# A change to a kernel

A Trainium2 kernel in raw Bass. Each change is traced through the code before it is run; then its result is given, and at the end why.

## The inputs

From the reference program:

~~~python
kernel_name = 'mk_gnn_resnorm_d2_gnn_r8_f70c3b'
~~~

The reference program's inputs, by name, type and shape:

~~~text
x: float32 [1250, 512]
src: int32 [21250]
dst: int32 [21250]
node_vec1: float32 [1250, 1]
L0_gnn_W1: float32 [512, 1024]
L0_gnn_b1: float32 [1024]
L0_gnn_W2: float32 [1024, 512]
L0_gnn_b2: float32 [512]
L0_gnn_eps: float32 [1]
L1_gnn_f_w1: float32 [64, 16]
L1_gnn_f_b1: float32 [16]
L1_gnn_f_w2: float32 [16, 16]
L1_gnn_f_b2: float32 [16]
L1_gnn_s1_w: float32 [4, 16, 512]
L1_gnn_s1_b: float32 [4, 512]
L1_gnn_b1_w: float32 [4, 16, 512]
L1_gnn_b1_b: float32 [4, 512]
L1_gnn_wq: float32 [4, 512, 512]
L1_gnn_bq: float32 [4, 512]
L1_gnn_wk: float32 [4, 512, 512]
L1_gnn_bk: float32 [4, 512]
L1_gnn_wv: float32 [4, 512, 512]
L1_gnn_bv: float32 [4, 512]
L1_gnn_wo: float32 [4, 512, 512]
L1_gnn_bo: float32 [4, 512]
L1_gnn_s2_w: float32 [4, 16, 512]
L1_gnn_s2_b: float32 [4, 512]
L1_gnn_b2_w: float32 [4, 16, 512]
L1_gnn_b2_b: float32 [4, 512]
L1_gnn_m_w1: float32 [4, 512, 512]
L1_gnn_m_b1: float32 [4, 512]
L1_gnn_m_w2: float32 [4, 512, 512]
L1_gnn_m_b2: float32 [4, 512]
~~~

## The kernel

This version passes the check below. Parts that the changes do not touch are left out, as marked.

~~~python
from contextlib import ExitStack
import numpy as np
import concourse.bass as bass
from concourse import mybir
ALU = mybir.AluOpType
ACT = mybir.ActivationFunctionType
AX = mybir.AxisListType
F32 = mybir.dt.float32
F32R = mybir.dt.float32r
BF16 = mybir.dt.bfloat16
F16 = mybir.dt.float16
I32 = mybir.dt.int32
P = 128
N = 1250
D = 512
# ... lines 16 to 18 left out
H = 4
KD = D // P
NT = -(-N // P)
NP = NT * P
ET = 125
NE = E // ET
# ... lines 25 to 29 left out
BANK = 512
# ... lines 31 to 34 left out
NG = NT // 2
UNITS = [(g, h, s) for g in range(NG) for h in range(H) for s in range(2)]
def rows(t):
    return min(P, N - t * P)
# ... lines 39 to 45 stand in the diff
def l0_jobs():
    jobs = [("XT", t, 0) for t in range(NT)]
    jobs += [("NB", m, g) for g in range(3) for m in range(KD)]
    jobs += [("H", m, g) for g in range(3) for m in range(H1 // P)]
    for job, step in ((("H", 0, 2), "C2"), (("H", 1, 1), "C1")):
        for g in (2, 1, 0):
            jobs = after(jobs, job, (step, g, 0))
    jobs = after(jobs, ("H", 7, 0), ("SIN", 0, 0))
    jobs = after(jobs, ("H", 3, 1), ("EXP", 0, 0))
    return jobs
def turned_and_dense(product, dense, weights):
    jobs = []
    for i in range(NT + 1):
        mine = [(product, i, 0)] if i < NT else []
# ... lines 60 to 88 left out
    for gh in range(2):
# ... lines 90 to 93 left out
class Counts:
    def __init__(self, jobs, before=None):
        self.jobs, self.products, self.before = jobs, [], before
        first = before.next_bank if before else 0
        self.made, self.act_out, self.dve_out, self.bank = {}, {}, {}, {}
        made, act, dve = before.end if before else (0, 0, 0)
        for kind, a, b in jobs:
# ... lines 101 to 121 left out
        self.made, self.act, self.dve, self.block = made, act, dve, block
def gnn_kernel(nc, x_in, src, dst, noise, W1, b1, W2, b2, eps0, f_w1, f_b1, f_w2, f_b2, s1_w, s1_b,
# ... lines 124 to 133 left out
    U = len(UNITS)
    GH = NG * H
# ... lines 136 to 146 left out
    W_IN_BLOCK = {"WO": 3, "M1": 4, "M2": 5, "Q": 6, "K": 7, "V": 8}
# ... lines 148 to 150 left out
        return (6 + KD - 1) * block + W_IN_BLOCK[kind] + 1 + (KD - 1) * (W_IN_BLOCK[kind] >= W_IN_BLOCK["WO"])
    def w_place(kind):
        return (W_IN_BLOCK[kind] + 1) % 2
# ... lines 154 to 159 stand in the diff
        def sb(name, shape, dt=F32):
            return ctx.enter_context(nc.sbuf_tensor(name, shape, dt))
        def sem(name):
# ... lines 163 to 181 stand in the diff
        offset = {}
        for name, size in SLAB:
            offset[name] = base
            base += size
        def at(part, plus, name, shape, dt=F32):
            return nc.alloc_sbuf_tensor_at(name, shape, dt, offset=offset[part] + plus)
        x = at("x", 0, "x", [P, NT, D])
# ... lines 189 to 215 stand in the diff
        x_high = at("w", 0, "x_high", [P, NT, D], F32R)
        x_low = at("x", 0, "x_low", [P, NT, D], F32R)
        mask_out = at("yp", 20480, "mask_out", [P, 2, NP])
        mask_log = at("yp", 30720, "mask_log", [P, 2, NP])
        hidden = at("kh", 0, "hidden", [P, H1 // P, N])
        w1_l0 = at("w", 20480, "w1_l0", [P, KD, H1])
        w2_l0 = at("w", 0, "w2_l0", [P, H1 // P, D])
        x1 = at("v", 0, "x1", [P, NT, D])
        iota_n = at("yp", 0, "iota_n", [P, NP], F16)
# ... lines 225 to 244 left out
        ps = ctx.enter_context(nc.psum_tensor("ps", [P, 8, BANK], F32))
        ps_flat = ps[:].rearrange("p b c -> p (b c)")
        idx_in, x_in_s, small_in, noise_in = sem("idx_in"), sem("x_loaded"), sem("small_in"), sem("noise_in")
        w1_in, w2_in, b2_in = sem("w1_in"), sem("w2_in"), sem("b2_in")
        consts = sem("consts")
# ... lines 250 to 252 left out
        hot_ready, hot_used = sem("hot_ready"), sem("hot_used")
        gap_ready, dst_hot_ready, minus_dst_ready = sem("dst_gap_ready"), sem("dst_hot_ready"), sem("minus_dst_ready")
        counts_out = sem("counts_out")
        cond_dve, cond_act = sem("cond_dve"), sem("cond_act")
        made = sem("product_made")
        act_out, dve_out = sem("copied_by_scalar"), sem("copied_by_vector")
        stat_s, mv_ready, rstd_ready, ve_s, biased = (
            sem("stats_made"), sem("mean_var_ready"), sem("rstd_ready"), sem("ve"), sem("bias_added"))
# ... lines 261 to 267 stand in the diff
        bqk_in, mb1_in, film_in = sem("bq_bk_in"), sem("m_b1_in"), sem("film_in")
        bv_in, bo_in, mb2_in = sem("bv_in"), sem("bo_in"), sem("m_b2_in")
        film_hi, film_ready = sem("film_high"), sem("film_ready")
        q_high, q_ready = sem("q_high"), sem("q_ready")
# ... lines 272 to 284 stand in the diff
            packed = eng.value_load(table[0:1, bass.ds(j, 1)], min_val=0, max_val=2 ** 24 - 1)
            first = eng.snap(packed & (QUADS_AT - 1)).with_bounds(min_val=0, max_val=NE - 1)
            quads = eng.snap((packed >> 8) & (BEFORE_AT // QUADS_AT - 1)).with_bounds(min_val=1, max_val=NE // HOT + 1)
            before = eng.snap(packed >> 14).with_bounds(min_val=0, max_val=NT * (NE // HOT + 1))
            return first, quads, before
        @block.sync
        def _(sp):
            for a, ind in enumerate((src, dst)):
# ... lines 293 to 337 left out
            for t in range(NT):
                sp.wait_ge(l0_ready, t + 1)
                sp.dma_start(x_first[t * P:t * P + rows(t)], x[0:rows(t), t, :]).then_inc(x1_saved, 16)
# ... lines 341 to 346 stand in the diff
                load_mask(0)
# ... lines 348 to 353 stand in the diff
                sp.wait_ge(film_ready, 2 * i + 1)
# ... lines 355 to 366 stand in the diff
                    load_row(1, bo, i + 1, bo_in)
                    load_col(0, bq, i + 1, bqk_in)
                    load_col(1, bk, i + 1, bqk_in)
# ... lines 370 to 373 left out
                if more:
                    sp.wait_ge(made, c.made + wo_m1.made["M1", KD - 1, 2])
                    load_w("Q", wq, i + 1)
                    sp.wait_ge(biased, i * 2 * NT + 2 * NT)
                    sp.wait_ge(h_ready, (i + 1) * 3 * KD)
                    load_row(2, m_b2, i + 1, mb2_in)
# ... lines 380 to 385 stand in the diff
            block_loads(last, False)
            sp.wait_ge(x1_saved, 16 * NT)
            for t in (*range(2, NT), 0, 1):
                if t == 2:
                    sp.wait_ge(summed, L * GH)
# ... lines 391 to 398 left out
        def _(pool):
            nc.gpsimd.memset(ident[:], 0.0).then_inc(consts, 1)
            nc.gpsimd.memset(half[:], -0.5).then_inc(consts, 1)
            nc.gpsimd.memset(edge[:, 0, :], -1.0).then_inc(consts, 1)
            nc.gpsimd.memset(edge[:, 1, :], -1.0).then_inc(consts, 1)
            pool.wait_ge(consts, 4)
            nc.gpsimd.affine_select(out=ident_r[:], in_=ident[:], compare_op=ALU.not_equal, fill=1.0, base=0,
                                    pattern=[[-1, P]], channel_multiplier=1).then_inc(consts, 1)
            nc.gpsimd.iota(iota_n[:], [[1, NP]], base=0, channel_multiplier=0,
                           allow_small_or_imprecise_dtypes=True).then_inc(consts, 1)
# ... lines 409 to 418 stand in the diff
                pool.sem_inc(passed)
                nc.gpsimd.tensor_scalar(ve[0:R, t:t + 1], mv[0:R, t, 1:2], EPS, None, ALU.add).then_inc(ve_s, 1)
                pool.wait_ge(ve_s, n + 1)
                nc.gpsimd.tensor_tensor(rstd[0:R, t:t + 1], ve[0:R, t:t + 1], half[0:R, :], ALU.pow).then_inc(rstd_ready, 1)
            def split_film(n):
                pool.wait_ge(film_in, (n + 1) * 12 * 16)
                pool.sem_inc(passed)
# ... lines 426 to 432 left out
            nc.gpsimd.affine_select(out=film_raw[0:32, 0:D], in_=film_raw[0:32, 0:D], compare_op=ALU.not_equal, fill=1.0,
                                    base=-17, pattern=[[0, D]], channel_multiplier=1).then_inc(padded, 1)
# ... lines 435 to 452 left out
            def add_bias(t, jl, c, row):
                R = rows(t)
                pool.wait_ge(dve_out, c.dve + jl.dve_out["FS", t, 0])
                nc.gpsimd.tensor_tensor(x[0:R, t, :], x[0:R, t, :], row_bias[0:R, row, :], ALU.add).then_inc(biased, 1)
            pool.wait_ge(x1_saved, 16 * NT)
# ... lines 458 to 463 stand in the diff
                nc.gpsimd.tensor_tensor(kh[:, 1, :, tile], q[:, :, tile], kh[:, 0, :, tile].bitcast(F32),
                                        ALU.subtract).then_inc(o_ready, 1)
            def pool_block(c, more):
# ... lines 467 to 472 stand in the diff
                for t in range(NT + 1):
                    if t + 2 < NT:
                        split_head_outputs(t + 2, i)
# ... lines 476 to 479 left out
                if more:
                    pool.wait_ge(made, c.made + wo_m1.made["FB", NT - 1, 0])
                    split_film(2 * i + 2)
                    pool.wait_ge(bo_in, i * 16 + 32)
                    for t in range(NT + 1):
                        if t < NT:
# ... lines 486 to 491 stand in the diff
            for t in (*range(2, NT), 0, 1):
                R = rows(t)
# ... lines 494 to 497 left out
                pool.wait_ge(biased, 2 * L * NT)
                nc.gpsimd.tensor_tensor(x[0:R, t, :], x[0:R, t, :], x1[0:R, t, :], ALU.add).then_inc(added, 1)
# ... lines 500 to 502 left out
        def _(act):
# ... lines 504 to 524 left out
            with act.Fori(0, NT // 2) as jj:
                for place in range(2):
                    j = act.snap(jj * 2 + place)
                    first, quads, before = edge_tiles(act, j)
# ... lines 529 to 557 left out
            def q_part(gh, i, queries_out=None):
                g, h = gh // H, gh % H
                wd = rows(2 * g) + rows(2 * g + 1)
                if gh < 2:
                    act.wait_ge(dve_out, queries_out)
                else:
                    act.wait_ge(scored, i * U + 2 * gh - 2)
                nc.scalar.copy(q_parts[:, gh % 2, 0, 0:wd], q[:, h, g * 2 * P:g * 2 * P + wd]).then_inc(q_high, 1)
            def split_head_outputs(t, i):
                R = rows(t)
                act.wait_ge(head_out, i * GH + (t // 2 + 1) * H)
                nc.scalar.copy(kh[:, 0, :, t * P:t * P + R], q[:, :, t * P:t * P + R]).then_inc(o_high, 1)
            def exp(u, i):
# ... lines 571 to 584 stand in the diff
                        q_part(a, c.block + 1, c.dve + jl.dve_out["Q", KD - 1, 2])
                    elif kind == "W":
# ... lines 587 to 589 left out
                        nc.scalar.copy(w[:, p, 0, :, :], w_raw[:, p, 1, :, :]).then_inc(w_high, 1)
# ... lines 591 to 593 left out
                    elif kind in ON_SCALAR:
                        act.wait_ge(made, c.made + jl.made[kind, a, b])
                        bank = ps[:, jl.bank[kind, a, b], :]
# ... lines 597 to 606 left out
                        else:
# ... lines 608 to 613 left out
                            nc.scalar.activation(relu_out[:, n % 2, 0:cn], bank[:, 0:cn], ACT.Relu,
                                                 bias=col_bias[:, 2, a:a + 1]).then_inc(act_out, 1)
                            act.wait_ge(act_out, c.act + jl.act_out[kind, a, b])
                            nc.scalar.copy(kh[:, 0, a, c0:c0 + cn], relu_out[:, n % 2, 0:cn]).then_inc(h_high, 1)
            def attention(c):
                i = c.block
                for u, (g, h, k) in enumerate(UNITS):
# ... lines 621 to 638 stand in the diff
                        nc.scalar.copy(w[:, p, 0, k, :], w_raw[:, p, 1, k, :]).then_inc(w_high, 1)
            products(qkv0, zero_now, 0)
# ... lines 641 to 648 left out
        def _(dve):
            step = [0]
            def chain(ins):
                step[0] += 1
                ins.then_inc(dv, 1)
                dve.wait_ge(dv, step[0])
# ... lines 655 to 732 left out
            def mask_tile(t):
# ... lines 734 to 738 left out
                nc.vector.tensor_scalar(mask_out[:, t % 2, :], counts[:, t, :], 0.5, NOTHING, ALU.is_lt,
                                        ALU.mult).then_inc(mask_dve, 1)
                dve.wait_ge(mask_dve, 2 * t + 2)
                dve.wait_ge(mask_ln, t + 1)
# ... lines 743 to 755 stand in the diff
                    chain(nc.vector.scalar_tensor_tensor(ph, kk, -part, ph, ALU.mult, ALU.add))
                nc.vector.tensor_scalar(emb[0:32, 0, :], ph, 3.1415925, -3.1415925, ALU.min, ALU.max).then_inc(cond_dve, 1)
                dve.wait_ge(cond_dve, 1)
                chain(nc.vector.scalar_tensor_tensor(kk, emb[0:32, 0, :], -1.0, emb[0:32, 0, :], ALU.mult, ALU.max))
                nc.vector.tensor_scalar(emb[0:32, 1, :], kk, -1.0, float(np.pi / 2), ALU.mult, ALU.add).then_inc(cond_dve, 1)
            def silu():
                dve.wait_ge(dve_out, l0.dve_out["C1", 2, 0])
                dve.sem_inc(cond_dve, 1)
# ... lines 764 to 776 left out
            for kind, a, b in l0.jobs:
# ... lines 778 to 785 left out
                bank = ps[:, l0.bank[kind, a, b], :]
                if kind == "NB":
                    if (a, b) == (0, 0):
                        dve.wait_ge(act_out, l0.act_out["XT", NT - 1, 0])
                    nc.vector.scalar_tensor_tensor(q[:, a, c0:c0 + cn], xT[:, a, c0:c0 + cn], eps1[:, 0:1],
                                                   bank[:, 0:cn], ALU.mult, ALU.add).then_inc(dve_out, 1)
                elif kind == "C1":
                    nc.vector.tensor_scalar(emb[0:16, 0, c0:c0 + cn], bank[0:16, 0:cn], f_bias[:, 0:1], None,
                                            ALU.add).then_inc(dve_out, 1)
                    if a == 2:
                        silu()
                else:
                    nc.vector.tensor_scalar(emb[0:16, 3, c0:c0 + cn], bank[0:16, 0:cn], f_bias[:, 1:2], None,
# ... lines 799 to 811 stand in the diff
                R = rows(t)
                if h == 0:
                    loads = MASK_PLACE.count(MASK_PLACE[t])
# ... lines 815 to 822 stand in the diff
                dve.wait_ge(masked, i * U + u + 1)
                nc.vector.tensor_scalar(small[0:R, u % 2, 1:2], small[0:R, u % 2, 0:1], -1.0, None,
                                        ALU.mult).then_inc(negm_s, 1)
            def head_output(gh, i):
# ... lines 827 to 835 stand in the diff
                    R = rows(a) if kind in ("Y", "N0", "T", "V", "WO", "M2") else P
                    if kind == "W":
# ... lines 838 to 840 left out
                        nc.vector.tensor_tensor(w[:, p, 1, :, :], w_raw[:, p, 1, :, :], w[:, p, 0, :, :].bitcast(F32),
                                                ALU.subtract).then_inc(w_ready, 1)
                        continue
                    if kind == "AV":
                        head_output(GH - 1, c.block)
                        continue
                    if kind == "S0":
                        mask(0, c.block + 1)
                        continue
# ... lines 850 to 856 stand in the diff
                        nc.vector.tensor_scalar(x[0:R, a, :], x[0:R, a, :], mv[0:R, a, 0:1], rstd[0:R, a:a + 1],
                                                ALU.subtract, ALU.mult).then_inc(l0_ready, 1)
                        dve.wait_ge(l0_ready, a + 1)
# ... lines 860 to 866 stand in the diff
                        n = b * KD + a
                        dve.wait_ge(h_high, c.block * 3 * KD + n + 1)
                        nc.vector.tensor_tensor(kh[:, 1, a, c0:c0 + cn], relu_out[:, n % 2, 0:cn],
                                                kh[:, 0, a, c0:c0 + cn].bitcast(F32), ALU.subtract).then_inc(h_ready, 1)
                        continue
                    if kind == "FS":
                        norm_tile(jl, c, before + a if jl is not qkv0 else n0_stats(a), a,
                                  None if jl is qkv0 or a == NT - 1 else before + a + 1)
# ... lines 875 to 880 left out
                    bank = ps[:, jl.bank[kind, a, b], :]
                    mine = c.dve + jl.dve_out[kind, a, b]
# ... lines 883 to 887 left out
                    elif kind == "Q":
# ... lines 889 to 891 left out
                        nc.vector.tensor_scalar(q[:, a, c0:c0 + cn], bank[:, 0:cn], col_bias[:, 0, a:a + 1],
                                                float(P ** -0.5), ALU.add, ALU.mult).then_inc(dve_out, 1)
                    elif kind == "K":
                        c0, cn = GROUPS[b]
                        nc.vector.scalar_tensor_tensor(kh[:, 1, a, c0:c0 + cn], bank[:, 0:cn], col_bias[:, 1, a:a + 1],
                                                       kh[:, 0, a, c0:c0 + cn].bitcast(F32), ALU.add,
                                                       ALU.subtract).then_inc(dve_out, 1)
# ... lines 899 to 906 stand in the diff
                        dve.wait_ge(dve_out, mine)
                        stats(a, y_stats(a))
                    else:
                        second = kind == "M2"
# ... lines 911 to 916 stand in the diff
                        dve.wait_ge(dve_out, mine)
                        stats(a, (2 * c.block + 2 + second) * NT + a)
                        if jl is m2_last and a >= 1:
# ... lines 920 to 925 left out
            def norm_tile(jl, c, n, a, n_next):
# ... lines 927 to 936 left out
                dve.wait_ge(dve_out, c.dve + jl.dve_out["FS", a, 0])
                dve.wait_ge(made, c.made + jl.made["FB", a, 0])
                nc.vector.scalar_tensor_tensor(y[0:R, a % 3, :], y[0:R, a % 3, :], rstd[0:R, a:a + 1],
                                               ps[0:R, jl.bank["FB", a, 0], :], ALU.mult, ALU.add).then_inc(dve_out, 1)
                if n_next is not None:
                    stats_end(a + 1, n_next)
            def attention(c):
# ... lines 944 to 965 stand in the diff
                        nc.vector.tensor_tensor(w[:, p, 1, kk, :], w_raw[:, p, 1, kk, :], w[:, p, 0, kk, :].bitcast(F32),
                                                ALU.subtract).then_inc(w_ready, 1)
# ... lines 968 to 978 left out
        def _(pe):
            mm = nc.tensor.matmul
# ... lines 981 to 992 left out
            for a in range(2):
                nc.tensor.transpose(ps[0:NT, 2 + a, 0:P], span[:, a, :], ident[:])
                mine = nc.tensor.transpose(ps[0:NT, 2 + a, P:NE], span[0:NE - P, 2 + a, :], ident[0:NE - P, 0:NE - P])
# ... lines 996 to 999 left out
            def turn_x(t):
                R = rows(t)
                bank = bank_of(l0, ("XT", t, 0), zero_now)
                for k in range(KD):
                    mine = nc.tensor.transpose(bank[:, k * P:k * P + R], x[0:R, t, k * P:(k + 1) * P], ident[0:R, 0:R])
# ... lines 1005 to 1008 left out
            for a, (value, onto) in enumerate(((0, ident), (1, ident), (1, earlier))):
                mine = mm(ps[0:1, 7, a * NT:(a + 1) * NT], bounds[:, value:value + 1], onto[0:NT, 0:NT], start=True, stop=True)
# ... lines 1011 to 1017 left out
            def count_block(j, place, quads, before):
                pe.wait_ge(counts_out, j + 1)
                def quad(q, first):
                    n = q * HOT
                    for m in range(HOT):
# ... lines 1023 to 1025 left out
                        for i in range(NT):
                            c0 = place * 3 * BANK + i * P
                            mine = mm(ps_flat[:, c0:c0 + P], hot[0:ET, m, i * P:(i + 1) * P], hot[0:ET, m, NP:NP + P],
# ... lines 1029 to 1040 left out
            def neighbour_sums(left, right):
                for kind, a, b in l0.jobs:
                    if kind == "NB":
                        c0, cn = GROUPS[b]
                        bank = bank_of(l0, (kind, a, b), zero_now)
                        for n in range(2):
                            for k in range(NT):
# ... lines 1048 to 1050 left out
                                mine = mm(bank[:, 0:cn], left[n](R, k)[:, a * P:(a + 1) * P], right(counts[0:R, k, c0:c0 + cn]),
# ... lines 1052 to 1059 left out
            for kind, a, b in l0.jobs:
                if kind in STEPS or kind in ("XT", "NB"):
                    continue
                bank = bank_of(l0, (kind, a, b), zero_now)
                if kind == "C1":
# ... lines 1065 to 1067 left out
                    mine = mm(bank[0:16, 0:cn], f_mats[0:64, 0:16], phase[0:64, 0, c0:c0 + cn], start=True, stop=True)
                elif kind == "C2":
                    pe.wait_ge(cond_dve, 4)
                    c0, cn = GROUPS[a]
                    mine = mm(bank[0:16, 0:cn], f_mats[0:16, 16:32], emb[0:16, 2, c0:c0 + cn], start=True, stop=True)
                elif kind == "H":
# ... lines 1074 to 1077 left out
                    for k in range(KD):
                        mine = mm(bank[:, 0:cn], w1_l0[:, k, a * P:(a + 1) * P], q[:, k, c0:c0 + cn],
# ... lines 1080 to 1082 left out
            def three_passes(to, left, right, first=True, final=True):
                for n, (a, b) in enumerate(PARTS):
                    mine = mm(to, left(a), right(b), start=first and n == 0, stop=final and n == 2)
                return mine
            def scores(u, i):
                g, h, k = UNITS[u]
                R = rows(2 * g + k)
                gh = u // 2
                if k == 0:
                    pe.wait_ge(q_ready, i * GH + gh + 1)
                if u >= 1:
                    pe.wait_ge(masked, i * U + u)
                for b, (c0, cn) in enumerate(((0, 512), (512, 512), (1024, 256))):
                    mine = three_passes(ps[0:R, b, 0:cn], lambda n: q_parts[:, gh % 2, n, k * P:k * P + R],
                                        lambda n: kh[:, n, h, c0:c0 + cn])
                mine.then_inc(scored, 1)
# ... lines 1099 to 1111 stand in the diff
                for kind, a, b in jl.jobs:
                    if kind == "AV":
                        for part in range(2):
# ... lines 1115 to 1121 stand in the diff
                    if kind == "WO" and a == 2:
                        pe.wait_ge(head_out, c.block * GH + GH)
                    bank = bank_of(jl, (kind, a, b), c)
                    if kind in ("FS", "FB"):
                        R = rows(a)
                        if a == 0 and kind == "FS":
                            pe.wait_ge(film_ready, norm + 1)
                            if jl is qkv0:
                                pe.wait_ge(cond_dve, 7)
                        c0 = 0 if kind == "FS" else D
                        mine = mm(bank[0:R, :], cond[:, a * P:a * P + R], film[:, c0:c0 + D], start=True, stop=True)
                    elif kind == "Y":
# ... lines 1134 to 1137 left out
                        for k in range(H1 // P):
                            mine = mm(bank[0:R, :], hidden[:, k, a * P:a * P + R], w2_l0[:, k, :], start=(k == 0),
                                      stop=(k == H1 // P - 1))
                    elif kind == "T":
                        R = rows(a)
                        pe.wait_ge(dve_out, c.dve + jl.dve_out["FB", a, 0])
                        for k in range(KD):
                            mine = nc.tensor.transpose(bank[:, k * P:k * P + R], y[0:R, a % 3, k * P:(k + 1) * P],
                                                       ident[0:R, 0:R])
                    elif kind in ("Q", "K", "M1"):
# ... lines 1148 to 1153 left out
                        for k in range(KD):
                            mine = three_passes(bank[:, 0:cn], lambda n: w[:, p, n, k, a * P:(a + 1) * P],
                                                lambda n: yT[:, n, k, c0:c0 + cn], k == 0, k == KD - 1)
                    else:
                        R = rows(a)
                        p = w_place(kind)
                        left = yT if kind == "V" else kh
# ... lines 1161 to 1166 left out
                        for k in range(KD):
                            mine = three_passes(bank[0:R, :], lambda n: left[:, n, k, a * P:a * P + R],
                                                lambda n: w[:, p, n, k, :], k == 0, k == KD - 1)
                    mine.then_inc(made, 1)
            def attention(c):
                i = c.block
                pe.wait_ge(dve_out, c.dve)
                for u, (g, h, k) in enumerate(UNITS):
                    R = rows(2 * g + k)
                    if u + 1 < U:
                        scores(u + 1, i)
# ... lines 1178 to 1194 stand in the diff
                attention(c)
                products(wo_m1, c, 2 * i + 1)
# ... lines 1197 to 1220 left out
~~~

## The check

Each version is built for the chip and then run in the instruction-level simulator with its race detector on. The run must end, and the outputs must be finite and agree with the reference within bounds. A version can fail by a data race, a semaphore race, a deadlock, NaN or inf, wrong values, a read of memory that it has not written, or a refusal by the build. The simulator fills memory that was never written with NaN and refuses most reads of bytes that still belong to an earlier tile.

## Change 1, to the kernel above

~~~diff
--- before.py
+++ after.py
@@ -39,7 +39,8 @@
 ON_SCALAR = ("XT", "H", "M1", "T", "K")
 ON_VECTOR = ("NB", "C1", "C2", "Y", "WO", "FS", "FB", "T", "M2", "Q", "K", "V")
 STEPS = ("W", "OS", "QP", "N0", "SIN", "EXP", "AV", "S0")
-MASK_PLACE = (0, 1, 2, 3, 4, 0, 2, 3, 4, 0)
+MASK_PLACE = (0, 1, 2, 3, 0, 2, 3, 0, 2, 3)
+HALVES = (range(0, NT // 2), range(NT // 2, NT))
 def after(jobs, job, step):
     n = jobs.index(job) + 1
     return jobs[:n] + [step] + jobs[n:]
@@ -154,6 +155,8 @@
     def w_loads(kind, block):
         c = W_IN_BLOCK[kind]
         return 3 * block + ((c + 1) // 2 if c % 2 else c // 2 + 1)
+    x_spill = nc.dram_tensor("x_spill", (NT * P, D), F32, kind="Internal").ap()
+    rec_dram = nc.dram_tensor("rec_dram", (2, 2 * P), F32, kind="Internal").ap()
     x_first = nc.dram_tensor("x_first", (NT * P, D), F32, kind="Internal").ap()
     mask_dram = nc.dram_tensor("mask_dram", (NT, P, NP), F32, kind="Internal").ap()
     with ExitStack() as ctx:
@@ -163,19 +166,21 @@
             return ctx.enter_context(nc.semaphore(name))
         ident_r = sb("ident", [P, P], F32R)
         ident = ident_r[:].bitcast(F32)
-        rep = sb("rep", [P, P])
+        freq = sb("freq", [32, 2])
         stat6 = sb("stat6", [P, NT, 6])
         mv = sb("mv", [P, NT, 2])
         rstd = sb("rstd", [P, NT])
         ve = sb("ve", [P, NT])
         half = sb("half", [P, 1])
+        minus_one = sb("minus_one", [P, 1])
         small = sb("small", [P, 2, 4])
+        rec = sb("rec", [P, 2, 2])
         eps1 = sb("eps1", [P, 1])
         table = sb("table", [1, NT + 1], I32)
         col_bias = sb("col_bias", [P, 3, KD])
         l0_bias = sb("l0_bias", [P, H1 // P])
         f_bias = sb("f_bias", [16, 2])
-        SLAB = [("x", 20480), ("cond", 5024), ("q", 20480), ("kh", 40960), ("v", 20480), ("yp", 40960), ("q_parts", 4096), ("s_first", 5120),
+        SLAB = [("x", 20480), ("v_low", 5120), ("cond", 5024), ("q", 20480), ("kh", 40960), ("v", 20480), ("yp", 40960), ("q_parts", 4096),
                 ("w", 32768), ("y", 6144), ("film", 4096), ("film_raw", 4096), ("row_bias", 6144)]
         base = -(-nc.sbuf_base // 32) * 32
         sb("slab", [P, sum(n for _, n in SLAB) // 4 + 8])
@@ -189,27 +194,38 @@
         cond = at("cond", 0, "cond", [96, N], F32R)
         q = at("q", 0, "q", [P, KD, N])
         kh = at("kh", 0, "kh", [P, 2, KD, NP], F32R)
-        v = at("v", 0, "v", [P, NT, D])
+        v = at("v", 0, "v", [P, NT, D], F32R)
+        v_low = at("x", 5120, "v_low", [P, NT, D], F32R)
+        v_sum = at("x", 5120, "v_sum", [P, NT, D])
         yT = at("yp", 0, "yT", [P, 2, KD, NP], F32R)
-        pT = at("yp", 0, "pT", [P, 2, NT + 1, 2 * P])
+        pT = at("yp", 0, "pT", [P, 2, NT + NT // 2, 2 * P], F32R)
         masks = [at("y", 0, "mask_y", [P, NP]), at("w", 0, "mask_w", [P, NP])] + [
-            at("yp", 22528 + 5120 * n, f"mask_{n}", [P, NP]) for n in range(3)]
+            at("yp", 30720 + 5120 * n, f"mask_{n}", [P, NP]) for n in range(2)]
         q_parts = at("q_parts", 0, "q_parts", [P, 2, 2, 2 * P], F32R)
         w = at("w", 0, "w", [P, 2, 2, KD, D], F32R)
         w_raw = at("w", 0, "w_raw", [P, 2, 2, KD, D])
         s = at("w", 16384, "s", [P, 2 * NP + 8])
-        masked_s = at("w", 26656, "masked_s", [P, NP])
-        s_first = at("s_first", 0, "s_first", [P, NP])
+        masked_s = at("w", 16384, "masked_s", [P, 2, NP])
+        s_first = at("x", 0, "s_first", [P, NP])
+        rep = at("row_bias", 0, "rep", [P, 2, 2 * P])
         def s_of(u):
             n = u % 2
             return s[0:rows(n + 2 * UNITS[u][0]), n * NP:(n + 1) * NP] if u else s_first[:]
         def masked_of(u):
-            return masked_s[0:rows(u % 2 + 2 * UNITS[u][0]), :] if u else s_first[:]
+            n = u % 2
+            return masked_s[0:rows(n + 2 * UNITS[u][0]), n, :] if u else s_first[:]
+        def turn_bank(half, R):
+            return ps_flat[:, (3 + 2 * half) * BANK:(3 + 2 * half) * BANK + NT // 2 * P].rearrange("p (t r) -> p t r", r=P)[:, :, 0:R]
+        def sums(gh, wd):
+            return ps[:, 7, gh % 2 * 2 * P:gh % 2 * 2 * P + wd]
+        def turned_places(gh, half):
+            first = HALVES[half][0]
+            return slice(first + half * (gh % 2) * (NT // 2), first + half * (gh % 2) * (NT // 2) + NT // 2)
         y = at("y", 0, "y", [P, 3, D])
         film = at("film", 0, "film", [96, 2 * D], F32R)
         film_raw = at("film_raw", 0, "film_raw_t", [96, 2 * D])
         row_bias = at("row_bias", 0, "row_bias_t", [P, 3, D])
-        relu_out = v[:, 0:2, :]
+        relu_out = at("v", 0, "relu_out", [P, 2, D])
         counts = at("kh", 0, "counts", [P, NT, NP])
         phase = at("yp", 20480, "phase", [64, 2, N])
         xT = at("q", 0, "xT", [P, KD, N])
@@ -261,7 +277,7 @@
         x_high_done, x_split, x_whole = sem("x_high"), sem("x_split"), sem("x_whole_again")
         l0_twice, l0_ready = sem("x_twice"), sem("l0_normed")
         mask_ln, mask_dve, mask_ready, mask_saved = sem("mask_ln"), sem("mask_dve"), sem("mask_ready"), [sem(f"mask_saved_{n}") for n in range(2)]
-        mask_in = [sem(f"mask_in_{n}") for n in range(5)]
+        mask_in = [sem(f"mask_in_{n}") for n in range(4)]
         padded, tails_clear = sem("padding_cleared"), sem("tails_clear")
         w_in = [sem("w_in_first"), sem("w_in_second")]
         w_high, w_ready = sem("w_high"), sem("w_ready")
@@ -272,13 +288,15 @@
         o_high, o_ready = sem("o_high"), sem("o_ready")
         h_high, h_ready = sem("h_high"), sem("h_ready")
         scored, masked, negm_s, exp_done = sem("scored"), sem("masked"), sem("neg_max"), sem("exp_done")
-        den_s, rep_ready = sem("denominator"), sem("reciprocal_spread")
-        turned, pT_out, summed, head_out = sem("turned"), sem("weights_out"), sem("summed"), sem("head_out")
+        den_s, rec_ready, rec_saved, rep_in = sem("denominator"), sem("reciprocal"), sem("reciprocal_saved"), sem("reciprocal_spread")
+        v_high, v_ready = sem("v_high"), sem("v_ready")
+        x_spilled, x_back = sem("x_spilled"), [sem(f"x_back_{t}") for t in range(NT)]
+        turned, p_high, p_ready, summed, head_out = sem("turned"), sem("weights_high"), sem("weights_ready"), sem("summed"), sem("head_out")
         x1_saved, x1_in, x1_late, added, y_out, out_s = sem("x1_saved"), sem("x1_in"), sem("x1_late"), sem("x1_added"), sem("y_out"), sem("out_written")
         passed = sem("passed_waits")
         block = ctx.enter_context(nc.Block())
         EXACT = 4096
-        CONSTS = 11
+        CONSTS = 12
         QUADS_AT, BEFORE_AT = 2 ** 8, 2 ** 14
         TILES_DONE = 13
         def edge_tiles(eng, j):
@@ -341,6 +359,12 @@
             load_w("K", wk, 0)
             def load_mask(t):
                 sp.dma_start(masks[MASK_PLACE[t]][:], mask_dram[t]).then_inc(mask_in[MASK_PLACE[t]], 16)
+            def spill_x(i):
+                for t in range(NT):
+                    sp.wait_ge(biased, i * 2 * NT + t + 1)
+                    sp.dma_start(x_spill[t * P:t * P + rows(t)], x[0:rows(t), t, :]).then_inc(x_spilled, 16)
+            def reload_x(t):
+                sp.dma_start(x[0:rows(t), t, :], x_spill[t * P:t * P + rows(t)]).then_inc(x_back[t], 16)
             def attention_loads(jl, c, i):
                 sp.wait_ge(made, c.made + jl.made["Q", KD - 1, 2])
                 load_w("V", wv, i)
@@ -348,6 +372,7 @@
                 sp.wait_ge(made, c.made + jl.made["K", KD - 1, 2])
                 load_w("WO", wo, i)
                 load_mask(1)
+            spill_x(0)
             attention_loads(qkv0, zero_now, 0)
             def block_loads(c, more):
                 i = c.block
@@ -355,12 +380,19 @@
                 load_film(i, s2_w, s2_b, b2_w, b2_b)
                 sp.wait_ge(made, c.made)
                 for t in range(2, NT):
-                    if t >= 5:
+                    if t == 4:
+                        sp.wait_ge(turned, i * U + 1)
+                        reload_x(0)
+                        reload_x(1)
+                    if t >= 4:
                         old = max(n for n in range(t) if MASK_PLACE[n] == MASK_PLACE[t])
                         sp.wait_ge(masked, i * U + UNITS.index((old // 2, H - 1, old % 2)) + 1)
                     load_mask(t)
                 sp.wait_ge(turned, i * U + U)
                 load_w("M1", m_w1, i)
+                sp.wait_ge(head_out, i * GH + GH)
+                for t in range(2, NT):
+                    reload_x(t)
                 if more:
                     sp.wait_ge(biased, i * 2 * NT + NT)
                     load_row(0, bv, i + 1, bv_in)
@@ -380,6 +412,7 @@
                     load_col(2, m_b1, i + 1, mb1_in)
                     sp.wait_ge(made, c.made + m2_qkv.made["M2", NT - 1, 0])
                     load_w("K", wk, i + 1)
+                    spill_x(i + 1)
                     attention_loads(m2_qkv, c, i + 1)
             with sp.Fori(0, L - 1) as i:
                 block_loads(now(i, sp), True)
@@ -409,10 +442,11 @@
             nc.gpsimd.iota(tl_i32[:], [[1, NE]], base=0, channel_multiplier=0).then_inc(consts, 1)
             nc.gpsimd.iota(edge_of_i[:], [[P, 2]], base=0, channel_multiplier=P).then_inc(consts, 1)
             nc.gpsimd.memset(earlier[:], 1.0).then_inc(consts, 1)
-            pool.wait_ge(consts, CONSTS - 2)
+            pool.wait_ge(consts, CONSTS - 3)
             nc.gpsimd.affine_select(out=earlier[:], in_=earlier[:], compare_op=ALU.is_gt, fill=0.0, base=0,
                                     pattern=[[1, NT]], channel_multiplier=-1).then_inc(consts, 1)
-            nc.gpsimd.iota(rep[0:32, 0:1].bitcast(I32), [[0, 1]], base=1, channel_multiplier=1).then_inc(consts, 1)
+            nc.gpsimd.memset(minus_one[:], -1.0).then_inc(consts, 1)
+            nc.gpsimd.iota(freq[:, 0:1].bitcast(I32), [[0, 1]], base=1, channel_multiplier=1).then_inc(consts, 1)
             def rstd_of(t, n):
                 R = rows(t)
                 pool.wait_ge(mv_ready, n + 1)
@@ -458,6 +492,41 @@
             pool.wait_ge(bo_in, 16)
             for t in range(NT):
                 add_bias(t, qkv0, zero_now, 1)
+            def q_part(gh, i):
+                g, h = gh // H, gh % H
+                wd = rows(2 * g) + rows(2 * g + 1)
+                pool.wait_ge(q_high, i * GH + gh + 1)
+                nc.gpsimd.tensor_tensor(q_parts[:, gh % 2, 1, 0:wd], q[:, h, g * 2 * P:g * 2 * P + wd],
+                                        q_parts[:, gh % 2, 0, 0:wd].bitcast(F32), ALU.subtract).then_inc(q_ready, 1)
+            def reciprocals(gh, i):
+                g = gh // H
+                for k in range(2):
+                    R = rows(2 * g + k)
+                    pool.wait_ge(exp_done, i * U + 2 * gh + k + 1)
+                    pool.sem_inc(passed)
+                    nc.gpsimd.tensor_scalar(small[0:R, k, 3:4], small[0:R, k, 2:3], 0.5, None, ALU.max).then_inc(den_s, 1)
+                    pool.wait_ge(den_s, i * U + 2 * gh + k + 1)
+                    nc.gpsimd.tensor_tensor(rec[0:R, gh % 2, k:k + 1], small[0:R, k, 3:4], minus_one[0:R, :],
+                                            ALU.pow).then_inc(rec_ready, 1)
+                    pool.wait_ge(rec_ready, i * U + 2 * gh + k + 1)
+                    pool.sem_inc(passed)
+                    nc.gpsimd.dma_start(rec_dram[gh % 2, k * P:k * P + R].rearrange("(p o) -> p o", o=1),
+                                        rec[0:R, gh % 2, k:k + 1]).then_inc(rec_saved, 16)
+            def spread_reciprocals(gh, i):
+                g = gh // H
+                wd = rows(2 * g) + rows(2 * g + 1)
+                pool.wait_ge(rec_saved, (i * GH + gh + 1) * 32)
+                pool.sem_inc(passed)
+                if gh >= 2:
+                    pool.wait_ge(head_out, i * GH + gh - 1)
+                pool.sem_inc(passed)
+                nc.gpsimd.dma_start(rep[:, gh % 2, 0:wd], rec_dram[gh % 2:gh % 2 + 1, 0:wd].broadcast_to([P, wd])).then_inc(rep_in, 16)
+            def pool_attention(i):
+                for gh in range(GH):
+                    reciprocals(gh, i)
+                    if gh + 2 < GH:
+                        q_part(gh + 2, i)
+                    spread_reciprocals(gh, i)
             def split_head_outputs(t, i):
                 tile = slice(t * P, t * P + rows(t))
                 pool.wait_ge(o_high, i * NT + t + 1)
@@ -467,6 +536,7 @@
                 i = c.block
                 pool.wait_ge(made, c.made)
                 split_film(2 * i + 1)
+                pool_attention(i)
                 pool.wait_ge(mb2_in, i * 16 + 16)
                 split_head_outputs(0, i)
                 split_head_outputs(1, i)
@@ -486,6 +556,10 @@
                             rstd_of(t, (2 * i + 3) * NT + t)
                         if t >= 1:
                             add_bias(t - 1, m2_qkv, c, 1)
+                    for gh in range(2):
+                        q_part(gh, i + 1)
+            for gh in range(2):
+                q_part(gh, 0)
             with pool.Fori(0, L - 1) as i:
                 pool_block(now(i, pool), True)
             pool_block(last, False)
@@ -571,14 +645,17 @@
                 g, h, k = UNITS[u]
                 R = rows(2 * g + k)
                 act.wait_ge(negm_s, i * U + u + 1)
-                if u >= 3:
-                    act.wait_ge(turned, i * U + u - 1)
+                if u >= 2:
+                    act.wait_ge(rec_ready, i * U + u - 1)
                 act.sem_inc(passed)
                 to = s_first[:] if u == 0 else s[0:R, bass.ds(p_place + (u % 2) * NP, NP)]
                 nc.scalar.activation(to, masked_of(u), ACT.Exp, bias=small[0:R, u % 2, 1:2],
                                      accum_out=small[0:R, u % 2, 2:3]).then_inc(exp_done, 1)
             def products(jl, c, norm):
                 for kind, a, b in jl.jobs:
+                    if kind == "V":
+                        act.wait_ge(dve_out, c.dve + jl.dve_out[kind, a, b])
+                        nc.scalar.copy(v[0:rows(a), a, :], v_sum[0:rows(a), a, :]).then_inc(v_high, 1)
                     if kind == "S0":
                         exp(0, c.block + 1)
                     if kind == "QP":
@@ -621,18 +698,16 @@
                     gh = u // 2
                     if k == 1 and gh + 2 < GH:
                         q_part(gh + 2, i)
+                    R = rows(2 * g + k)
+                    act.wait_ge(turned, i * U + u + 1)
+                    for half in range(2):
+                        nc.scalar.copy(pT[:, 0, turned_places(gh, half), k * P:k * P + R], turn_bank(half, R)).then_inc(p_high, 1)
                     if u + 1 < U:
                         exp(u + 1, i)
                     if u == U - 1:
                         act.wait_ge(scored, i * U + U)
                         split_head_outputs(0, i)
                         split_head_outputs(1, i)
-                    R = rows(2 * g + k)
-                    act.wait_ge(turned, i * U + u + 1)
-                    if gh >= 2 and k == 0:
-                        act.wait_ge(head_out, i * GH + gh - 1)
-                    turn = ps_flat[:, 3 * BANK:3 * BANK + (NT + 1) * P].rearrange("p (t r) -> p t r", r=P)
-                    nc.scalar.copy(pT[:, gh % 2, :, k * P:k * P + R], turn[:, :, 0:R]).then_inc(pT_out, 1)
                     if 0 <= u - U // 2 < KD:
                         p, k = w_place("WO"), u - U // 2
                         act.wait_ge(w_in[p], w_loads("WO", i) * 16)
@@ -743,13 +818,13 @@
                 nc.vector.tensor_tensor(mask_out[:, t % 2, :], mask_out[:, t % 2, :], mask_log[:, t % 2, :],
                                         ALU.add).then_inc(mask_ready, 1)
             def noise_phases():
-                freq = rep[0:32, 1:2]
-                chain(nc.vector.tensor_copy(freq, rep[0:32, 0:1].bitcast(I32)))
-                chain(nc.vector.tensor_scalar(freq, freq, float(np.float32(2.0 * np.pi / 16)), None, ALU.mult))
+                step_of = freq[:, 1:2]
+                chain(nc.vector.tensor_copy(step_of, freq[:, 0:1].bitcast(I32)))
+                chain(nc.vector.tensor_scalar(step_of, step_of, float(np.float32(2.0 * np.pi / 16)), None, ALU.mult))
                 dve.wait_ge(noise_in, 16)
                 dve.wait_ge(made, l0.made["NB", KD - 1, 2])
                 ph, kk = phase[0:32, 0, :], phase[0:32, 1, :]
-                chain(nc.vector.tensor_scalar(ph, ph, freq, None, ALU.mult))
+                chain(nc.vector.tensor_scalar(ph, ph, step_of, None, ALU.mult))
                 chain(nc.vector.tensor_scalar(kk, ph, float(1.0 / (2.0 * np.pi)), ROUND, ALU.mult, ALU.add))
                 chain(nc.vector.tensor_scalar(kk, kk, ROUND, None, ALU.subtract))
                 for part in TWO_PI:
@@ -799,13 +874,21 @@
                                             ALU.add).then_inc(dve_out, 1)
                     if a == 2:
                         condition_parts()
-            nc.vector.memset(v[:, NT - 1, :], 0.0).then_inc(tails_clear, 1)
-            def q_part(gh, i):
-                g, h = gh // H, gh % H
-                wd = rows(2 * g) + rows(2 * g + 1)
-                dve.wait_ge(q_high, i * GH + gh + 1)
-                nc.vector.tensor_tensor(q_parts[:, gh % 2, 1, 0:wd], q[:, h, g * 2 * P:g * 2 * P + wd],
-                                        q_parts[:, gh % 2, 0, 0:wd].bitcast(F32), ALU.subtract).then_inc(q_ready, 1)
+            nc.vector.memset(v[:, NT - 1, :].bitcast(F32), 0.0).then_inc(tails_clear, 1)
+            nc.vector.memset(v_low[:, NT - 1, :].bitcast(F32), 0.0).then_inc(tails_clear, 1)
+            def v_low_part(t, i):
+                dve.wait_ge(v_high, i * NT + t + 1)
+                R = rows(t)
+                nc.vector.tensor_tensor(v_low[0:R, t, :], v_sum[0:R, t, :], v[0:R, t, :].bitcast(F32),
+                                        ALU.subtract).then_inc(v_ready, 1)
+            def weights_low(u, i):
+                gh, k = u // 2, u % 2
+                R = rows(2 * (gh // H) + k)
+                for half in range(2):
+                    places = turned_places(gh, half)
+                    dve.wait_ge(p_high, (i * U + u) * 2 + half + 1)
+                    nc.vector.tensor_tensor(pT[:, 1, places, k * P:k * P + R], turn_bank(half, R),
+                                            pT[:, 0, places, k * P:k * P + R].bitcast(F32), ALU.subtract).then_inc(p_ready, 1)
             def mask(u, i):
                 g, h, k = UNITS[u]
                 t = 2 * g + k
@@ -815,8 +898,8 @@
                     nth = MASK_PLACE[:t + 1].count(MASK_PLACE[t])
                     dve.wait_ge(mask_in[MASK_PLACE[t]], i * 16 * loads + 16 * nth)
                 dve.wait_ge(scored, i * U + u + 1)
-                if u >= 1:
-                    dve.wait_ge(exp_done, i * U + u)
+                if u >= 2:
+                    dve.wait_ge(turned, i * U + u - 1)
                 dve.sem_inc(passed)
                 nc.vector.tensor_tensor_reduce(masked_of(u), ps_flat[0:R, 0:NP], masks[MASK_PLACE[t]][0:R, :],
                                                1.0, LOWEST, ALU.add, ALU.max, small[0:R, u % 2, 0:1]).then_inc(masked, 1)
@@ -827,9 +910,9 @@
                 g, h = gh // H, gh % H
                 wd = rows(2 * g) + rows(2 * g + 1)
                 dve.wait_ge(summed, i * GH + gh + 1)
-                dve.wait_ge(pT_out, i * U + 2 * gh + 2)
-                nc.vector.tensor_tensor(q[:, h, g * 2 * P:g * 2 * P + wd], ps[:, 6 + gh % 2, 0:wd],
-                                        pT[:, gh % 2, NT, 0:wd], ALU.mult).then_inc(head_out, 1)
+                dve.wait_ge(rep_in, (i * GH + gh + 1) * 16)
+                nc.vector.tensor_tensor(q[:, h, g * 2 * P:g * 2 * P + wd], sums(gh, wd),
+                                        rep[:, gh % 2, 0:wd], ALU.mult).then_inc(head_out, 1)
             def products(jl, c, norm):
                 before = (norm + 1) * NT
                 for kind, a, b in jl.jobs:
@@ -850,7 +933,6 @@
                     if kind == "OS":
                         continue
                     if kind == "QP":
-                        q_part(a, c.block + 1)
                         continue
                     if kind == "N0":
                         dve.wait_ge(rstd_ready, y_stats(a) + 1)
@@ -860,7 +942,7 @@
                         stats(a, n0_stats(a))
                         if a == NT - 1:
                             nc.vector.memset(kh[:, :, :, N:NP].bitcast(F32), 0.0).then_inc(tails_clear, 1)
-                            dve.wait_ge(tails_clear, 2)
+                            dve.wait_ge(tails_clear, 3)
                         continue
                     if kind == "M1":
                         c0, cn = GROUPS[b]
@@ -899,8 +981,11 @@
                     elif kind == "V":
                         if a == 0:
                             dve.wait_ge(bv_in, c.block * 16 + 32)
-                        nc.vector.tensor_tensor(v[0:R, a, :], bank[0:R, :], row_bias[0:R, 0, :],
+                            dve.wait_ge(x_spilled, (c.block + 2) * NT * 16)
+                        nc.vector.tensor_tensor(v_sum[0:R, a, :], bank[0:R, :], row_bias[0:R, 0, :],
                                                 ALU.add).then_inc(dve_out, 1)
+                        if a >= 1:
+                            v_low_part(a - 1, c.block + 1)
                     elif kind == "Y":
                         dve.wait_ge(l0_twice, 2 * a + 2)
                         nc.vector.tensor_tensor(x[0:R, a, :], bank[0:R, :], x[0:R, a, :], ALU.add).then_inc(dve_out, 1)
@@ -911,6 +996,8 @@
                         if jl is m2_last:
                             dve.wait_ge(added, (a - 2) % NT + 1)
                         dve.wait_ge(biased, (2 * c.block + second) * NT + a + 1)
+                        if not second:
+                            dve.wait_ge(x_back[a], c.block * 16 + 16)
                         nc.vector.tensor_tensor(x[0:R, a, :], bank[0:R, :], x[0:R, a, :], ALU.add).then_inc(dve_out, 1)
                         if jl is not m2_last and a >= 1:
                             continue
@@ -944,22 +1031,13 @@
                 i = c.block
                 for u, (g, h, k) in enumerate(UNITS):
                     R = rows(2 * g + k)
-                    dve.wait_ge(exp_done, i * U + u + 1)
-                    nc.vector.tensor_scalar(small[0:R, u % 2, 2:3], small[0:R, u % 2, 2:3], 0.5, None,
-                                            ALU.max).then_inc(den_s, 1)
-                    dve.wait_ge(den_s, (i * U + u) * 2 + 1)
-                    nc.vector.reciprocal(small[0:R, u % 2, 3:4], small[0:R, u % 2, 2:3]).then_inc(den_s, 1)
-                    dve.wait_ge(den_s, (i * U + u) * 2 + 2)
-                    if u >= 1:
-                        dve.wait_ge(turned, i * U + u)
-                    nc.vector.tensor_scalar(rep[0:R, :], ident[0:R, :], 0.0, small[0:R, u % 2, 3:4], ALU.mult,
-                                            ALU.add).then_inc(rep_ready, 1)
                     if u + 1 < U:
                         mask(u + 1, i)
-                    if k == 1 and u // 2 + 2 < GH:
-                        q_part(u // 2 + 2, i)
+                    if u == 0:
+                        v_low_part(NT - 1, i)
                     if k == 1 and u >= 2:
                         head_output(u // 2 - 1, i)
+                    weights_low(u, i)
                     if 1 <= u - U // 2 <= KD:
                         p, kk = w_place("WO"), u - U // 2 - 1
                         dve.wait_ge(w_high, w_parts("WO", i) - KD + 1 + kk)
@@ -1099,13 +1177,21 @@
             def weigh(gh, part, i):
                 g, h = gh // H, gh % H
                 wd = rows(2 * g) + rows(2 * g + 1)
+                weights = (i * U + 2 * gh + 1) * 2 + part + 1
+                pe.wait_ge(p_high, weights)
                 if part == 0:
-                    pe.wait_ge(pT_out, i * U + 2 * gh + 2)
-                    if gh >= 2:
-                        pe.wait_ge(head_out, i * GH + gh - 1)
-                for t in range(5 * part, 5 * part + 5):
-                    mine = mm(ps[:, 6 + gh % 2, 0:wd], v[:, t, h * P:(h + 1) * P], pT[:, gh % 2, t, 0:wd],
-                              start=(t == 0), stop=(t == NT - 1))
+                    if gh == 0:
+                        pe.wait_ge(v_ready, i * NT + NT)
+                    if gh >= 1:
+                        pe.wait_ge(head_out, i * GH + gh)
+                place = turned_places(gh, part).start - HALVES[part][0]
+                for n, (a, b) in enumerate(((1, 0), (0, 0), (0, 1))):
+                    if b == 1:
+                        pe.wait_ge(p_ready, weights)
+                    for t in HALVES[part]:
+                        left = (v, v_low)[a][:, t, h * P:(h + 1) * P]
+                        mine = mm(sums(gh, wd), left, pT[:, b, place + t, 0:wd], start=(n == 0 and t == 0),
+                                  stop=(n == 2 and t == NT - 1))
                 if part == 1:
                     mine.then_inc(summed, 1)
             def products(jl, c, norm):
@@ -1115,7 +1201,7 @@
                             weigh(GH - 1, part, c.block)
                     if kind == "S0":
                         pe.wait_ge(dve_out, c.dve + jl.dve_out["V", NT - 4, 0])
-                        pe.wait_ge(tails_clear, 2)
+                        pe.wait_ge(tails_clear, 3)
                         scores(0, c.block + 1)
                     if kind in STEPS:
                         continue
@@ -1178,17 +1264,17 @@
                     if u >= 2:
                         weigh(u // 2 - 1, k, i)
                     pe.wait_ge(exp_done, i * U + u + 1)
-                    pe.wait_ge(rep_ready, i * U + u + 1)
-                    if u >= 1:
-                        pe.wait_ge(pT_out, i * U + u)
-                    turn = ps_flat[:, 3 * BANK:]
-                    for t in range(NT):
-                        if u:
-                            nc.tensor.transpose(turn[:, t * P:t * P + R].bitcast(F32R),
-                                                s_of(u)[:, t * P:(t + 1) * P].bitcast(F32R), ident_r[0:R, 0:R])
-                        else:
-                            nc.tensor.transpose(turn[:, t * P:t * P + R], s_of(u)[:, t * P:(t + 1) * P], ident[0:R, 0:R])
-                    nc.tensor.transpose(turn[:, NT * P:NT * P + R], rep[0:R, :], ident[0:R, 0:R]).then_inc(turned, 1)
+                    for half, tiles in enumerate(HALVES):
+                        turn = turn_bank(half, R)
+                        if u >= 1:
+                            pe.wait_ge(p_ready, (i * U + u - 1) * 2 + half + 1)
+                        for t in tiles:
+                            if u:
+                                mine = nc.tensor.transpose(turn[:, t - tiles[0], :].bitcast(F32R),
+                                                           s_of(u)[:, t * P:(t + 1) * P].bitcast(F32R), ident_r[0:R, 0:R])
+                            else:
+                                mine = nc.tensor.transpose(turn[:, t - tiles[0], :], s_of(u)[:, t * P:(t + 1) * P], ident[0:R, 0:R])
+                    mine.then_inc(turned, 1)
             products(qkv0, zero_now, 0)
             with pe.Fori(0, L - 1) as i:
                 c = now(i, pe)
~~~

### Trace

1. Hunks in order.
 - Constants: `MASK_PLACE` drops to 4 places; `HALVES` is new.
 - DRAM: `x_spill`, `rec_dram` (2 rows of 256).
 - SBUF: `rep` becomes `freq`, `minus_one`, `rec`; slab loses `s_first`, gains `v_low`.
 - Views: `v` becomes F32R; `v_low`/`v_sum` at x+5120; `pT` is [P,2,15,256]; masks move; `masked_s` lies on `s`; `s_first` on `x`; `rep` on `row_bias`; turn banks 3-6; `sums` in bank 7.
 - Semaphores: `rec_ready`, `rec_saved`, `rep_in`, `v_high`, `v_ready`, `x_spilled`, `x_back[t]`, `p_high`, `p_ready`.
 - SP: `spill_x`, `reload_x`.
 - Pool: `q_part`, `reciprocals`, `spread_reciprocals`.
 - ACT: V copy, `pT` copies by half, new `exp` wait.
 - DVE: `v_low_part`, `weights_low`, changed `mask` and `head_output` waits.
 - PE: `weigh` in three passes on bank 7, transposes by half.

2. Space. The slab swaps 5120 bytes for 5120, and `rep` (512 per partition) gives way to 8+4+16. `v_low` spans x+5120 to x+25600, exactly x plus the new 5120. `pT` is 2·15·1024 = 30720, where the masks begin; two masks end at 40960. It fits.

3. Tails. `v_low` tile 9 starts at x+23552, above x's 20480, so reloads of x never touch its zeros. Both memsets run once, and `pe.wait_ge(tails_clear, 3)` matches three increments (v, v_low, kh). Rows 98..127 are written before the first weighing.

4. Is x saved before `v_sum` and `s_first` overwrite it? V with a=0 waits `x_spilled, (c.block + 2) * NT * 16`. With block -1 for the first products (`bv_in, c.block * 16 + 32` gives 16), that is 160 = ten DMAs, the whole sum. Spills wait on `biased`, which follows the FS reads. Tiles 0 and 1 return after `turned, i * U + 1`; their 4096 bytes lie inside `s_first` (5120), already transposed. Tiles 2.. return after `head_out, i * GH + GH`. WO waits `x_back[a]`, one semaphore per tile. Closed by those lines.

5. Is `masked_s` on top of `s` safe? Mask u waits `turned, i * U + u - 1`, so unit u-2, in the same place, is transposed. Exp runs in place and PE reads after `exp_done`. For u=1 the bytes held V weights; `scored` 2 follows all V matmuls on PE, whose matmuls complete in program order. `p_place` is set in lines left out.

6. PSUM. Scores use banks 0-2, halves use 3-4 and 5-6, sums bank 7. ACT copies a half, DVE subtracts after that `p_high`, and PE rewrites after that half's `p_ready`. Both parities share bank 7, and the next group's start clears the bank's bits; `pe.wait_ge(head_out, i * GH + gh)` puts that start after the previous group was finished and read. The DVE subtraction has one PSUM input. No collision here.

7. `pT`. Half 0 always uses places 0-4. ACT's copy for unit 2gh+2 waits its `turned`, issued after `weigh(gh, 0)` on PE, so the earlier read is done. Half 1 alternates 5-9 and 10-14. Start is set only at n=0, t=0 and stop at n=2, t=9; part 1 continues the group.

8. V parts. ACT copies `v_sum` to `v` after `dve_out`, DVE subtracts in place after `v_high`, and gh=0 waits `v_ready, i * NT + NT`. The last tile's subtraction comes at u=0. Good.

9. Waits for a cycle. Pool gh=2 spreads after `head_out` 1, produced by DVE at u=3; that needs `summed` 1 (PE at u=2,3) and spread 0, issued earlier. Exp(8) needs the reciprocal of unit 6, on Pool after spread 2. `q_part(2)` comes after reciprocals 0, while scores(4) is issued at u=3. No cycle found. The old q part is free because ACT's `q_high` follows `scored, i * U + 2 * gh - 2`.

10. `rep` on row 0 of `row_bias`. Spread 0 follows exp of units 0 and 1; mask(1) on DVE is behind all V adds, the readers of bv. The next bv load is queued on SP behind the `head_out` GH wait. Closed.

11. Can two spreads be in flight on `rep_in`? `spread_reciprocals(0)` issues a DMA with `.then_inc(rep_in, 16)`. Pool then runs `reciprocals(1)`, which waits `exp_done` 3 and 4, then `q_part(3)`, then spread 1, which waits `rec_saved` 64 and, since gh is 1, no `head_out`. None of these waits on `rep_in`. The only wait on it is DVE's `dve.wait_ge(rep_in, (i * GH + gh + 1) * 16)` in `head_output(0)`, at u=3 after `mask(4)`. Exp of unit 3 needs mask(3), from DVE's u=2, before that wait. So spread 1 may be posting increments while spread 0 has not finished, and the wait for 16 can be met by a mixture.

12. Does a middle trip order them? For spread gh+1, Pool waits `head_out` gh, which shows `head_output(gh-1)` done and therefore only spread gh-1. Spread gh stays open, so the overlap repeats. Both come from the Pool queue, but the Trainium skill's DMA page says sixteen engines finish independently and that two in-flight DMAs sharing a semaphore can fill each other's count; it asks for one semaphore per in-flight slot. By contrast `x_back` and `mask_in` have one per slot. `rec_saved` shares too, but is awaited only at its full sum of 32 per head. So this suspicion stays open as a fault.

13. `rec_dram` reuse. The k=0 store of gh+2 writes row gh%2 that spread gh reads. It waits exp of unit 2gh+4, whose mask DVE issues at u=2gh+3, just before `head_output(gh)` waits `rep_in`. Nothing printed orders the spread's read before this store; the page states that nothing orders DMAs across the engines. The k=1 store follows mask(2gh+5), after that wait, and is safe. This is a second missing order, a data race.

14. Rest. CONSTS is 12 and the Pool wait stays at 9. `freq` keeps the iota's role. `exp` for u>=2 waits the reciprocal of u-2, protecting `small`. GpSimd's new compute operands are all in SBUF.

15. Weighing. Two orders are missing on the new reciprocal path: `rep_in` shared by spreads gh and gh+1, open from heads 0 and 1, and `rec_dram` rewritten from head 2. The first is met earlier, and its wait can be satisfied by different DMAs, so a semaphore race is forecast. If the checker takes Pool's DMAs as in order, both would vanish and the rest looks sound.

Verdict before the run: it fails with a semaphore race (chance of passing: 27 in 100).

### Result

The version passed the check. It also gave the right result on a Trainium2 chip.

## Why change 1 passed

A near version failed with a data race:

~~~text
RaceCondition: Single-core race (core 0)
WRITE(w_raw_64) without proper synchronization with prior op READ(rep_68) which is DVE instruction #770, but this WRITE is only synchronized with DVE instructions through #769. The current op is SDMA packets on HWDGE queue of SP (qSPDynamicHW) engines 0,1,2,3,4,5,6,7,8,9,10,11,12,13,14,15 (#92 on engine 0).
Prior Instruction I-5553 : DVE TensorTensor wait:S[reciprocal_spread]>=R[DVE_tmp_5550] out=[dt.float32@q_51_set+3524:[[5000, 128], [1, 226]]] in=[dt.float32@ps_set+3584:[[4096, 128], [1, 226]], dt.float32@rep_68_set:[[512, 128], [1, 226]]] op=AluOpType.mult  update:S[head_out]++1
[cut]
~~~

From that version to this one:

~~~diff
--- before.py
+++ after.py
@@ -208,5 +208,5 @@
         masked_s = at("w", 16384, "masked_s", [P, 2, NP])
         s_first = at("x", 0, "s_first", [P, NP])
-        rep = at("w", 26688, "rep", [P, 2, 2 * P])
+        rep = at("row_bias", 0, "rep", [P, 2, 2 * P])
         def s_of(u):
             n = u % 2
@@ -391,5 +391,5 @@
                 sp.wait_ge(turned, i * U + U)
                 load_w("M1", m_w1, i)
-                sp.wait_ge(summed, i * GH + GH)
+                sp.wait_ge(head_out, i * GH + GH)
                 for t in range(2, NT):
                     reload_x(t)
~~~

Most exposed was where `rep` lies. The near version kept it at `w` + 26688, inside place 1's raw half (24576 to 32768), into which `load_w("M1", m_w1, i)` writes after only `sp.wait_ge(turned, i * U + U)`. The message pairs a `w_raw_64` write by SP's DMA with DVE's read of `rep_68`. Width 226, `q` offset 3524 and `ps` offset 3584 identify head 18's output; the writer is likely the M1 load. `turned` shows that the transposes finished, not that DVE read `rep`.

Here `rep` takes the 2048 bytes of `row_bias` row 0. Its next other writer is `load_row(0, bv, i + 1, bv_in)`. The `biased` wait before it is already met by the earlier bias adds, so the order comes from `sp.wait_ge(head_out, i * GH + GH)`, which SP passes first. The old `summed` wait would show PE done, but not DVE's read of `rep` for the last head; that mix was not run.

The spreads hold too: spread gh+1 waits for the full `rec_saved`, whose last 32 come from stores issued after spread gh. The Trainium skill's DMA page says all 16 engines post on SWDGE and that each +1 lands after that engine's earlier writes.

The trace in hindsight. Steps 11, 12, 13 and 15 went wrong. Step 11 quoted "waits `rec_saved` 64" and dismissed it because the wait does not name `rep_in`. Half of that 64 comes from head 1's two stores, which follow spread 0 on the Pool queue. On SWDGE every one of 16 engines posts their +1, strongly ordered after that engine's earlier writes. `pool.wait_ge(rec_saved, (i * GH + gh + 1) * 32)` therefore shows spread 0 landed before spread 1 is issued, and increments cannot mix.

Step 12's "spread gh stays open" is false for the same reason. So is step 13: head gh+2's store follows spread gh+1, whose `rec_saved` wait already covers spread gh, so its read of `rec_dram` is over. Step 15 counts both as missing orders and forecasts a semaphore race from the first, so it is false with them. The passing version has neither fault. Step 10 did close the near version's risk, with the right line.

To carry over. When SWDGE DMAs share a semaphore, check whether a full-count wait on a later DMA of the same Pool queue already proves the earlier one landed. When a scratch buffer moves onto bytes that a load refills, check that the load waits for the scratch's last reader, not merely for an earlier stage.
